# A change to a kernel

A Trainium2 kernel in raw Bass. Each change is traced through the code before it is run; then its result is given, and at the end why.

## The inputs

The reference program's inputs, by name, type and shape:

~~~text
x: float32 [50000, 128]
src: int32 [25000]
dst: int32 [25000]
edge_attr_16: float32 [25000, 16]
L0_gnn_W1: float32 [128, 256]
L0_gnn_b1: float32 [256]
L0_gnn_W2: float32 [256, 128]
L0_gnn_b2: float32 [128]
L1_gnn_w1l: float32 [128, 128]
L1_gnn_b1l: float32 [128]
L1_gnn_w1r: float32 [128, 128]
L1_gnn_w2l: float32 [128, 128]
L1_gnn_b2l: float32 [128]
L1_gnn_w2r: float32 [128, 128]
L2_gnn_lin_w: float32 [3, 128, 128]
L2_gnn_edge_w1: float32 [3, 16, 128]
L2_gnn_edge_b1: float32 [3, 128]
L2_gnn_edge_w2: float32 [3, 128, 128]
L2_gnn_edge_b2: float32 [3, 128]
L2_gnn_bias: float32 [3, 128]
L2_gnn_ln_w: float32 [3, 128]
L2_gnn_ln_b: float32 [3, 128]
L3_gnn_W_in: float32 [128, 128]
L3_gnn_a_src_in: float32 [2, 64]
L3_gnn_a_dst_in: float32 [2, 64]
L3_gnn_b_in: float32 [128]
L3_gnn_W_h: float32 [2, 128, 128]
L3_gnn_a_src_h: float32 [2, 2, 64]
L3_gnn_a_dst_h: float32 [2, 2, 64]
L3_gnn_b_h: float32 [2, 128]
L3_gnn_W_out: float32 [128, 128]
L3_gnn_a_src_out: float32 [2, 64]
L3_gnn_a_dst_out: float32 [2, 64]
L3_gnn_b_out: float32 [128]
~~~

## The kernel

This version passes the check below. Parts that the changes do not touch are left out, as marked.

~~~python
import concourse.bass as bass
from concourse import mybir
from contextlib import ExitStack
P = 128
N = 50000
E = 25000
D = 128
ED = 16
T = -(-E // P)
EP = T * P
QUADS = T // 4
QR = 4 * P
HALF = T // 2
NROW = EP + N
GW = D + 2
# ... lines 16 to 20 left out
KINDS = ["X", "C1", "C2", "S1", "S2", "LA", "LA", "LB", "GA", "GA", "GA", "GZ"]
class Steps:
    def __init__(self, sem, order, by=1, start=0, stages=KINDS, turns=QUADS):
        self.sem, self.order, self.by, self.start, self.stages, self.turns = sem, order, by, start, stages, turns
    def at(self, stage, turn, step=None):
        names = self.order.get(self.stages[stage], ())
        before = self.turns * sum(len(self.order.get(k, ())) for k in self.stages[:stage])
        k = 0 if step is None else names.index(step) + 1
        return turn * (self.by * len(names)) + (self.start + self.by * (before + k))
    def last(self, stage, turn, step):
        return self.at(stage, turn, step) - self.by * len(self.order[self.stages[stage]])
def gnn_program(nc, a, out):
    f32, i32 = mybir.dt.float32, mybir.dt.int32
    ALU, ACT, AX = mybir.AluOpType, mybir.ActivationFunctionType, mybir.AxisListType
    ds = bass.ds
    ctx = ExitStack()
    with ctx:
# ... lines 38 to 59 left out
        linw = sb("linw", [P, 3, D])
        ew1 = sb("ew1", [ED, 3, D])
# ... lines 62 to 66 left out
        WX = sb("WX", [P, 4, GW + 2])
        gb_c = sb("gb_c", [P, 4])
        b2_r, b2l_r, lnw_r, lnb_r, gout_r, c2_r = (
# ... lines 70 to 94 left out
        NV = sb("NV", [P, 4, T])
# ... lines 96 to 101 left out
        S = sb("S", [P, 4, P])
# ... lines 103 to 106 left out
        U = sb("U", [P, 4, D])
        GN = sb("GN", [P, 4, D])
        UT = sb("UT", [P, QR])
        OT = sb("OT", [P, QR])
        H1T = sb("H1T", [P, 2, QR])
        RO = sb("RO", [P, 4, GW])
# ... lines 113 to 115 left out
        sd, rs, nb = (sb(n, [P, 4]) for n in ("sd", "rs", "nb"))
# ... lines 117 to 119 left out
        eat = sb("eat", [ED, QR])
# ... lines 121 to 145 left out
        PS = ctx.enter_context(nc.psum_tensor("PS", [P, 8, 512], f32))
        def bank(b, w=D, k=4):
            return PS[:, b, 0:k * w].rearrange("p (j c) -> p j c", j=k)
        def pair(b, w=GW):
            return PS[:, b:b + 2, :].rearrange("p b (j c) -> p (b j) c", j=2)[:, :, 0:w]
        def wide(v, n):
            return v.unsqueeze(2).to_broadcast([v.shape[0], v.shape[1], n])
        def on4(v):
            return v.unsqueeze(1).to_broadcast([P, 4, D])
# ... lines 155 to 174 left out
        def psteps(name, order, by=1):
            return [Steps(sem(f"{name}{b}"), {"P": order}, by, 0, ["P"], PLAIN_TURNS) for b in (0, 1)]
# ... lines 177 to 183 left out
        q_st = {t: psteps(f"q_st{t}_", (t,), 16) for t in ("t1", "t2", "t3", "t4", "t8", "t9", "t10", "t11", "out")}
        AGG = ("C1", "C2", "S1", "S2", "LA", "LB", "GA", "GZ")
        four = ("t3", "t2", "t1", "t0")
        def steps(name, order, by=1, start=0):
            return Steps(sem(name), order, by, start)
        idxed = steps("idxed", {k: ("slots",) for k in KINDS})
        gat = [steps(f"gat{j}", {k: ("rows",) for k in KINDS}, 16) for j in range(4)]
# ... lines 191 to 197 left out
        eas = steps("eas", {k: ("attr",) for k in ("LA", "LB")}, 16)
        st_t = steps("st_t", {k: ("table",) for k in KINDS if k != "GZ"}, 16)
        st_x = steps("st_x", {k: ("rows",) for k in ("X", "C2", "S1", "S2", "LB")}, 16)
        st_o = [steps(f"st_o{j}", {"GZ": ("rows",)}, 16) for j in range(4)]
        vd = steps("vd", {
            "X": ("copy", "stats", "aggr", "rs", "nb"),
            "C1": ("own", "comb", "h1b"),
            "C2": ("own", "comb", "bias", "x", "stats", "aggr", "rs", "nb"),
            "S1": ("comb", "rB"),
            "S2": ("comb", "x", "stats", "aggr", "rs", "nb"),
            "LA": ("comb", "stats", "aggr", "rs", "nb"),
            "LB": ("comb", "stats", "aggr", "rs", "nb", "lnw", "lnb", "x", "stats2", "aggr2", "rs2", "nb2"),
            "GA": ("den", "comb", "dene", "rden", "norm"),
            "GZ": ("den", "comb", "dene", "rden", "norm", "bias", "x")})
        pd = steps("pd", {
            "C1": ("uT", "h1a", "h1b", "rows"), "S1": ("oT", "uT", "hT", "rA", "rB"), "S2": ("gT", "rows"),
# ... lines 214 to 222 stand in the diff
        m_p = Steps(sem("m_p"), {"mid": ("scan", "rowmax", "getmax", "rowown", "getown", "tile")}, 1, 0, ["mid"], 0)
        m_v = Steps(sem("m_v"), {"mid": ("es", "max", "maxes", "own", "owns", "power", "weights")}, 1, 0, ["mid"], 0)
        m_a = Steps(sem("m_a"), {"mid": ("exp",)}, 1, 0, ["mid"], 0)
        m_idx = sem("m_idx")
        ATTENTION = [s for s, k in enumerate(KINDS) if k in ("GA", "GZ")]
        OWN_SRC = {1: TAB[1], 2: TAB[2], 3: TAB[3], 4: SELF, 8: TAB[8], 9: TAB[9], 10: TAB[10], 11: TAB[11]}
        X_SRC = {2: XR[0], 4: XR[2], 7: XR[4], 11: XR[7]}
        X_DST = {0: XR[0], 2: XR[2], 3: SELF, 4: XR[4], 7: XR[7]}
        STAGES = list(enumerate(KINDS))
        LAST = QUADS - 1
        def quad_rows(t, Q):
            return t[ds(Q * QR, QR), :].rearrange("(j p) c -> p j c", p=P)
        def plain_rows(t, base):
            return t[ds(base, QR), :].rearrange("(p j) c -> p j c", j=4)
        def stage_stored(eng, s):
            for st in (st_t, st_x):
                if KINDS[s] in st.order:
                    eng.wait_ge(st.sem, st.at(s, LAST, st.order[KINDS[s]][-1]))
# ... lines 241 to 277 left out
        def attention_middle(dve, v, link, s):
# ... lines 279 to 283 left out
            dve.wait_ge(m_free.sem, m_free.at(s, LAST, "t0"))
            v.tensor_copy(ES[:, :, :], G[:, :, D:GW].rearrange("p t h -> p h t")).then_inc(m_v.sem, 1)
# ... lines 286 to 369 left out
        def _(sp):
# ... lines 371 to 383 left out
            with sp.Fori(0, LAST) as n:
                sp.wait_ge(e_tr, n)
                sp.dma_start(ea_in[:, :, :], ea[ds(n * QR, QR), :].rearrange("(p j) c -> p j c", j=4)).then_inc(e_ld, 16)
                alone(sp, (e_cp, n + 1))
                sp.dma_start(EAT[:, ds(n * QR, QR)], eat[:, :]).then_inc(e_st, 16)
            sp.dma_start(ea_last[0:(E - LAST * QR) // 4, :, :],
                         ea[LAST * QR:E, :].rearrange("(p j) c -> p j c", j=4)).then_inc(e_ld, 16)
            sp.wait_ge(e_cp, QUADS)
            sp.dma_start(EAT[:, LAST * QR:EP], eat[:, :]).then_inc(e_st, 16)
            sp.wait_ge(e_st, 16 * QUADS)
            def plain(m, bases):
# ... lines 395 to 397 left out
                def keep(name, tab, b, ready, rows, shift=EP):
# ... lines 399 to 401 left out
                    sp.dma_start(plain_rows(tab, bases[b] + shift), rows).then_inc(q_st[name][b].sem, 16)
                for b in (0, 1):
                    keep("t1", TAB[1], b, (q_a[b].sem, q_a[b].at(0, m, "g1")), PGN[b])
                for b in (0, 1):
                    keep("t2", TAB[2], b, (q_a[b].sem, q_a[b].at(0, m, "t1")), PRO[b][0][:, :, 0:D])
                for b in (0, 1):
                    keep("t3", TAB[3], b, (q_a[b].sem, q_a[b].at(0, m, "g2")), PGN[b])
                for b in (0, 1):
                    keep("t4", TAB[4], b, (q_a[b].sem, q_a[b].at(0, m, "rA")), PRO[b][1][:, :, 0:D])
# ... lines 411 to 421 left out
            for s, kind in STAGES:
                if s:
                    stage_stored(sp, s - 1)
                def quad(n):
                    return LAST - n if isinstance(n, int) else n * (-1) + LAST
                def load_attr(n):
                    alone(sp, (pd_e.sem, pd_e.at(s, n) if isinstance(n, int) and n == 0 else pd_e.last(s, n, "rT")))
                    sp.dma_start(eat[:, :], EAT[:, ds(quad(n) * QR, QR)]).then_inc(eas.sem, 16)
                def load(n):
                    first = isinstance(n, int) and n == 0
                    if kind in own.order:
                        used, step = {"C1": (vd, "own"), "C2": (vd, "own"), "S1": (pd, "oT")}.get(kind, (vd, "comb"))
                        sp.wait_ge(used.sem, used.at(s, n) if first else used.last(s, n, step))
                        w = GW if kind in hself.order else D
                        sp.dma_start(OWN[:, :, 0:w], quad_rows(OWN_SRC[s], quad(n))).then_inc(own.sem, 16)
# ... lines 437 to 480 stand in the diff
            g.memset(ident[:, :], 0.0).then_inc(c_pool, 1)
            g.iota(iota_row[:, :], [[1, P]], base=0, channel_multiplier=0,
                   allow_small_or_imprecise_dtypes=True).then_inc(c_pool, 1)
            g.memset(eps[:, :], LN_EPS).then_inc(c_pool, 1)
            g.memset(ones_row[:, :], 1.0).then_inc(c_pool, 1)
            pool.wait_ge(c_pool, 4)
            g.affine_select(out=ident[:, :], in_=ident[:, :], compare_op=ALU.not_equal, fill=1.0, base=0,
                            pattern=[[-1, P]], channel_multiplier=1).then_inc(c_pool, 1)
# ... lines 489 to 507 left out
            g.memset(GN[:, :, :], 0.0).then_inc(pd.sem, 4)
            pool.wait_ge(p_ready, 1)
            pool.wait_ge(p_fill, 16)
            with pool.Fori(0, QUADS) as n:
                for j in range(4):
                    pool.wait_ge(n_sc[j], n * 16)
                g.tensor_copy(idx_slot[:, 0:4], idx_dst[:, ds(n * 4, 4)]).then_inc(n_idx, 1)
                g.tensor_copy(node_slot[:, :, :], node_val[:, ds(n * 4, 4), :]).then_inc(n_val, 1)
# ... lines 516 to 522 left out
            with pool.Fori(0, QUADS) as n:
                g.tensor_copy(idx_slot[:, 0:4], idx_src[:, ds(n * 4, 4)]).then_inc(n_idx, 1)
# ... lines 525 to 530 left out
                g.tensor_copy(node_src[:, ds(n * 4, 4), :], node_slot[:, :, :]).then_inc(n_cp, 1)
                pool.wait_ge(n_cp, n + 1)
            def gather_quad(s, table, idx, w, n, half):
                Q4 = n * (-4) + 4 * LAST
# ... lines 535 to 538 left out
                g.tensor_copy(idx_slot[:, at:at + 4], idx[:, ds(Q4, 4)]).then_inc(idxed.sem, 1)
# ... lines 540 to 559 left out
            for s, kind in STAGES[1:]:
# ... lines 561 to 566 left out
                def messages(n):
                    Q4 = n * (-4) + 4 * LAST
# ... lines 569 to 571 left out
                    g.tensor_copy(G[:, ds(Q4, 4), D:GW],
                                  PT[:, 0:2, ds(Q4, 4)].rearrange("p h j -> p j h")).then_inc(mprod.sem, 1)
                def own_rows(n):
                    Q4 = n * (-4) + 4 * LAST
                    pool.wait_ge(own.sem, own.at(s, n, "rows"))
# ... lines 577 to 580 left out
                    if kind == "GZ":
                        for j in range(4):
                            pool.wait_ge(st_o[j].sem, st_o[j].at(s, n))
                        g.tensor_copy(idx_slot[:, 0:4], idx_dst[:, ds(Q4, 4)]).then_inc(m_idx, 1)
# ... lines 585 to 597 left out
        def _(dve):
# ... lines 599 to 700 left out
            def plain(m):
# ... lines 702 to 716 left out
                    dve.wait_ge(q_a[b].sem, q_a[b].at(0, m, "t1"))
# ... lines 718 to 735 left out
                for t, r, before in ((8, 0, "t2"), (9, 1, "t4"), (10, 0, "t8"), (11, 1, "t9")):
                    for b in (0, 1):
# ... lines 738 to 741 left out
                        v.tensor_copy(PRO[b][r], pair(4 * b + 2)).then_inc(q.sem, 1)
                for b in (0, 1):
                    q = q_v[b]
                    dve.wait_ge(q_a[b].sem, q_a[b].at(0, m, "g3"))
                    v.tensor_tensor(PXT[b], PXT[b], on4(gout_r[:, :]), ALU.add).then_inc(q.sem, 1)
# ... lines 747 to 762 left out
            v.tensor_scalar(te2[:, :], te2[:, :], -1.0, 1.0, ALU.mult, ALU.add).then_inc(p_va, 1)
# ... lines 764 to 770 left out
            def select(s, n, j):
                Q4 = n * (-4) + 4 * LAST
                weight = {"C": wgcn, "S": winv}.get(KINDS[s][0])
                dve.wait_ge(agg.sem, agg.last(s, n, f"t{0 if j == 3 else j}"))
                if j == 3:
                    v.tensor_tensor(LO[:, :, :], iota_row[0:1, :].unsqueeze(1).to_broadcast([1, 4, P]),
                                    wide(relL[:, ds(Q4, 4)], P), ALU.is_equal)
                if weight is None:
                    i = v.tensor_scalar(S[:, j, :], iota_row[:, :], rel[:, ds(Q4 + j, 1)], None, ALU.is_equal)
                else:
                    i = v.tensor_scalar(S[:, j, :], iota_row[:, :], rel[:, ds(Q4 + j, 1)], weight[:, ds(Q4 + j, 1)],
                                        ALU.is_equal, ALU.mult)
                i.then_inc(sel.sem, 1)
            def message(s, n, j):
                if j == 3:
                    dve.wait_ge(pd_e.sem, pd_e.at(s, n, "em"))
                dve.wait_ge(gat[j].sem, gat[j].at(s, n, "rows"))
                v.scalar_tensor_tensor(MP[:, j, 0:D], M[:, j, 0:D], wl2[:, ds(n * (-4) + (4 * LAST + j), 1)],
                                       bank(5)[:, j, :], ALU.mult, ALU.add).then_inc(mprod.sem, 1)
            def step(s, n, ins, name, *meanwhile):
                ins.then_inc(vd.sem, 1)
                for work in meanwhile:
                    work()
                alone(dve, (vd.sem, vd.at(s, n, name)))
# ... lines 795 to 803 left out
            def coef(s, n, k="", w1_=()):
                dve.wait_ge(ad.sem, ad.at(s, n, "sd" + k))
                step(s, n, v.reciprocal(rs[:, :], sd[:, :]), "rs" + k, *w1_)
                v.scalar_tensor_tensor(nb[:, :], mv[:, :, 0], -1.0, rs[:, :], ALU.mult, ALU.mult).then_inc(vd.sem, 1)
            def aggregated(s, n):
                dve.wait_ge(agg.sem, agg.at(s, n, "t0"))
                dve.wait_ge(carry.sem, carry.at(s, n, "t0"))
            A4ps = PS[:, 0:4, 0:D]
            def finish(s, kind, n, ahead):
                Q4 = n * (-4) + 4 * LAST
                s3, s2, s1, s0 = ahead
                if kind in ("C1", "C2"):
                    dve.wait_ge(own.sem, own.at(s, n, "rows"))
                    if kind == "C1":
                        dve.wait_ge(pd.sem, pd.last(s, n, "uT"))
                    else:
                        dve.wait_ge(st_x.sem, st_x.at(s, n))
                        dve.wait_ge(ad.sem, ad.at(s, n))
# ... lines 822 to 824 left out
                if kind == "C1":
                    v.tensor_tensor(U[:, :, :], A4ps, U[:, :, :], ALU.add).then_inc(vd.sem, 1)
                    for work in (s3, s2, s1, s0):
                        work()
                    dve.wait_ge(pd.sem, pd.at(s, n, "h1b"))
                    v.tensor_scalar(H1T[:, 1, :], PS[:, 6, :], b1[:, 1:2], 0.0, ALU.add, ALU.max).then_inc(vd.sem, 1)
                elif kind == "C2":
                    step(s, n, v.tensor_tensor(U[:, :, :], A4ps, U[:, :, :], ALU.add), "comb", s3)
                    step(s, n, v.tensor_tensor(U[:, :, :], U[:, :, :], on4(b2_r[:, :]), ALU.add), "bias", s2)
                    dve.wait_ge(xin.sem, xin.at(s, n, "rows"))
# ... lines 835 to 837 left out
                elif kind == "S1":
                    dve.wait_ge(pd.sem, pd.last(s, n, "uT"))
                    aggregated(s, n)
                    v.tensor_copy(U[:, :, :], A4ps).then_inc(vd.sem, 1)
                    for work in (s3, s2, s1, s0):
                        work()
                    dve.wait_ge(pd.sem, pd.at(s, n, "rB"))
                    dve.wait_ge(st_x.sem, st_x.at(s, n))
                    v.tensor_tensor(RB[:, :, :], bank(4), on4(b2l_r[:, :]), ALU.add).then_inc(vd.sem, 1)
                elif kind == "S2":
                    dve.wait_ge(own.sem, own.at(s, n, "rows"))
                    dve.wait_ge(st_x.sem, st_x.at(s, n))
                    dve.wait_ge(ad.sem, ad.last(s, n, "g"))
                    aggregated(s, n)
                    step(s, n, v.tensor_tensor(U[:, :, :], A4ps, OWN[:, :, 0:D], ALU.add), "comb", s3)
                    dve.wait_ge(xin.sem, xin.at(s, n, "rows"))
# ... lines 854 to 857 left out
                elif kind in ("LA", "LB"):
                    dve.wait_ge(ad.sem, ad.last(s, n, "n" if kind == "LA" else "g"))
# ... lines 860 to 865 left out
                else:
                    aggregated(s, n)
                    ps = PT[:, 2:4, ds(Q4, 4)].rearrange("p h j -> p j h")
                    v.tensor_tensor(den[:, :, :], PS[:, 0:4, D:GW], ps, ALU.add).then_inc(vd.sem, 1)
                    dve.wait_ge(hself.sem, hself.at(s, n, "own"))
                    if kind == "GA":
                        dve.wait_ge(pd.sem, pd.last(s, n, "uT"))
                    step(s, n, v.tensor_tensor(U[:, :, :], A4ps, OWN[:, :, 0:D], ALU.add), "comb", s3)
                    step(s, n, v.tensor_scalar_add(den[:, :, :], den[:, :, :], 1e-16), "dene", s2)
                    step(s, n, v.reciprocal(den[:, :, :], den[:, :, :]), "rden", s1)
                    for h in (0, 1):
                        uh = U[:, :, 64 * h:64 * h + 64]
                        i = v.tensor_tensor(uh, uh, wide(den[:, :, h], 64), ALU.mult)
                    if kind == "GA":
                        i.then_inc(vd.sem, 1)
                        s0()
                    else:
                        step(s, n, i, "norm", s0)
                        step(s, n, v.tensor_tensor(U[:, :, :], U[:, :, :], on4(gout_r[:, :]), ALU.add), "bias")
                        dve.wait_ge(xin.sem, xin.at(s, n, "rows"))
                        for j in range(4):
                            dve.wait_ge(st_o[j].sem, st_o[j].at(s, n))
# ... lines 888 to 894 stand in the diff
                sums(s, n, U, "2")
                coef(s, n, "2")
            for s, kind in STAGES:
                if kind == "X":
                    with dve.Fori(0, QUADS) as n:
                        for j in (3, 2, 1, 0):
                            dve.wait_ge(gat[j].sem, gat[j].at(s, n, "rows"))
                        dve.wait_ge(st_x.sem, st_x.at(s, n))
                        dve.wait_ge(ad.sem, ad.at(s, n))
                        step(s, n, v.tensor_copy(U[:, :, :], M[:, :, 0:D]), "copy")
                        sums(s, n, U)
                        coef(s, n)
                    continue
                if kind in hself.order:
                    with dve.Fori(0, QUADS) as n:
                        Q4 = n * (-4) + 4 * LAST
                        for j in (3, 2, 1, 0):
                            dve.wait_ge(gat[j].sem, gat[j].at(s, n, "rows"))
# ... lines 913 to 923 stand in the diff
                    select(s, 0, j)
                if kind in ("LA", "LB"):
                    for j in (3, 2, 1, 0):
                        message(s, 0, j)
                with dve.Fori(0, LAST) as n:
                    quad(n, True)
                quad(LAST, False)
        @block.tensor
        def _(pe):
            def turn(o, i):
                k = i.shape[0]
                return nc.tensor.transpose(o, i, ident[0:k, 0:k])
            def mm(o, l, r, start=True, stop=True):
                return nc.tensor.matmul(o, l, r, start=start, stop=stop)
# ... lines 938 to 964 left out
            pe.wait_ge(e_cp, LAST)
# ... lines 966 to 968 left out
            def turn4(o, rows):
                for j in range(4):
                    i = turn(o[:, P * j:P * j + P], rows[:, j, :])
                return i
            def rows4(o, hT, w):
                for j in range(4):
                    i = mm(o[:, j, :], hT[:, P * j:P * j + P], w)
                return i
            def plain(m):
                for b in (0, 1):
                    pe.wait_ge(q_v[b].sem, q_v[b].at(0, m))
                    pe.wait_ge(q_a[b].sem, q_a[b].at(0, m, "g1"))
                    turn4(PS[:, 4 * b], PGN[b]).then_inc(q_p[b].sem, 1)
                for b in (0, 1):
                    pe.wait_ge(q_a[b].sem, q_a[b].at(0, m, "gT1"))
                    mm(PS[:, 4 * b + 1], w1[:, 0:P], PTT[b]).then_inc(q_p[b].sem, 1)
                    mm(PS[:, 4 * b + 2], w1[:, P:2 * P], PTT[b]).then_inc(q_p[b].sem, 1)
# ... lines 986 to 992 left out
                for b in (0, 1):
                    pe.wait_ge(q_a[b].sem, q_a[b].at(0, m, "g2"))
                    turn4(PS[:, 4 * b], PGN[b]).then_inc(q_p[b].sem, 1)
                for b in (0, 1):
                    pe.wait_ge(q_a[b].sem, q_a[b].at(0, m, "gT2"))
                    mm(PS[:, 4 * b + 1], w1r[:, :], PTT[b]).then_inc(q_p[b].sem, 1)
                for b in (0, 1):
                    pe.wait_ge(q_a[b].sem, q_a[b].at(0, m, "h2"))
                    rows4(bank(4 * b + 2), PHT[b][:, 0, :], w2l[:, :]).then_inc(q_p[b].sem, 1)
                    rows4(bank(4 * b + 3), PHT[b][:, 0, :], w2r[:, :]).then_inc(q_p[b].sem, 1)
                for b in (0, 1):
                    pe.wait_ge(q_a[b].sem, q_a[b].at(0, m, "g3"))
                    turn4(PS[:, 4 * b], PGN[b]).then_inc(q_p[b].sem, 1)
                for l, hT, at in ((0, lambda b: PTT[b], "gT3"), (1, lambda b: PHT[b][:, 0, :], "h8"),
                                  (2, lambda b: PHT[b][:, 1, :], "h9"), (3, lambda b: PHT[b][:, 0, :], "h10")):
                    for b in (0, 1):
                        pe.wait_ge(q_a[b].sem, q_a[b].at(0, m, at))
                        if l < 3:
                            mm(PS[:, 4 * b + 1], WX[:, l, 0:D], hT(b)).then_inc(q_p[b].sem, 1)
                        if l:
                            pe.wait_ge(q_v[b].sem, q_v[b].at(0, m, f"r{7 + l}"))
                        rows4(pair(4 * b + 2), hT(b), WX[:, l, 0:GW]).then_inc(q_p[b].sem, 1)
            with pe.Fori(0, PLAIN_TURNS - 1) as m:
                plain(m)
# ... lines 1017 to 1026 stand in the diff
                for j in range(4):
                    i = mm(bank(5)[:, j, :], H1T[:, 0, P * j:P * j + P], ew2[:, l, :], False, j == 3)
                i.then_inc(pd_e.sem, 1)
            def tile(s, n, j):
                kind = KINDS[s]
                w = GW if kind in hself.order else D
                if j == 3:
                    if kind in hself.order:
                        pe.wait_ge(mprod.sem, mprod.at(s, n, "quad"))
                    pe.wait_ge(vd.sem, vd.last(s, n, "comb"))
                A = PS[:, j, 0:w]
                pe.wait_ge(sel.sem, sel.at(s, n, f"t{j}"))
                if kind in hself.order:
                    mm(A, S[:, j, :], G[:, ds(n * (-4) + (4 * LAST + j), 1), :].rearrange("p t c -> p (t c)"), True, False)
                elif kind in ("LA", "LB"):
                    pe.wait_ge(mprod.sem, mprod.at(s, n, f"t{j}"))
                    mm(A, S[:, j, :], MP[:, j, 0:D], True, False)
                else:
                    pe.wait_ge(gat[j].sem, gat[j].at(s, n, "rows"))
                    mm(A, S[:, j, :], M[:, j, 0:D], True, False).then_inc(m_free.sem, 1)
                pe.wait_ge(carry.sem, carry.at(s, n) + (3 - j))
                mm(A, LO[:, j, :], C[:, 0:w], False, True).then_inc(agg.sem, 1)
            def finish(s, kind, n, ahead):
                t3, t2, t1, t0 = ahead
# ... lines 1051 to 1054 left out
                if kind == "C1":
                    pe.wait_ge(vd.sem, vd.at(s, n, "comb"))
                    turn4(PS[:, 4], U).then_inc(pd.sem, 1)
                    t3()
                    pe.wait_ge(ad.sem, ad.at(s, n, "uT"))
                    mm(PS[:, 5, :], w1[:, 0:P], UT[:, :]).then_inc(pd.sem, 1)
                    mm(PS[:, 6, :], w1[:, P:2 * P], UT[:, :]).then_inc(pd.sem, 1)
                    t2()
                    pe.wait_ge(ad.sem, ad.at(s, n, "h1a"))
# ... lines 1064 to 1069 left out
                    i.then_inc(pd.sem, 1)
                    t0()
                elif kind == "C2":
                    for t in ahead:
                        t()
                elif kind == "S1":
                    pe.wait_ge(own.sem, own.at(s, n, "rows"))
                    turn4(PS[:, 5], OWN[:, :, 0:D]).then_inc(pd.sem, 1)
                    pe.wait_ge(vd.sem, vd.at(s, n, "comb"))
                    turn4(PS[:, 4], U).then_inc(pd.sem, 1)
                    t3()
                    pe.wait_ge(ad.sem, ad.at(s, n, "uT"))
                    mm(PS[:, 6, :], w1l[:, :], UT[:, :], True, False)
                    mm(PS[:, 6, :], w1r[:, :], OT[:, :], False, True).then_inc(pd.sem, 1)
                    t2()
                    pe.wait_ge(ad.sem, ad.at(s, n, "hT"))
                    rows4(bank(7), H1T[:, 0, :], w2l[:, :]).then_inc(pd.sem, 1)
# ... lines 1087 to 1099 stand in the diff
                    pe.wait_ge(ad.sem, ad.at(s, n, "n"))
                    turn4(PS[:, 6], GN).then_inc(pd.sem, 1)
                    t1()
                    pe.wait_ge(ad.sem, ad.at(s, n, "nT"))
# ... lines 1104 to 1116 stand in the diff
                    pe.wait_ge(vd.sem, vd.at(s, n, "norm"))
                    turn4(PS[:, 4], U).then_inc(pd.sem, 1)
                    t1()
                    pe.wait_ge(ad.sem, ad.at(s, n, "uT"))
                    half_rows(pair(6, GW + 2), OT[:, :], WX[:, s - 7, :], (0, 1))
# ... lines 1122 to 1148 stand in the diff
                return nc.scalar.activation(o, i, fn, **kw)
            nc.scalar.preload_act_table(ACT.Sqrt)
            act.wait_ge(c_pool, 5)
            with act.Fori(0, QUADS) as n:
                act.wait_ge(e_tr, n + 1)
                act.wait_ge(e_st, n * 16)
                f(eat[:, :].rearrange("c (p j) -> c j p", j=4),
                  PS[0:ED, 7, :].rearrange("c (j p) -> c j p", j=4), ACT.Copy).then_inc(e_cp, 1)
            act.wait_ge(p_va, 1)
            f(sd[:, 0:1], te4[:, 0:1], ACT.Sqrt, bias=eps[:, :]).then_inc(p_a, 1)
            act.wait_ge(c_load, LOADED)
            def norm(m, b, k, before):
                act.wait_ge(q_v[b].sem, q_v[b].at(0, m, f"aggr{k}"))
                f(PSD[b], PMV[b][:, :, 1], ACT.Sqrt, bias=eps[:, :]).then_inc(q_a[b].sem, 1)
            def apply(m, b, k, st):
                act.wait_ge(q_v[b].sem, q_v[b].at(0, m, f"nb{k}"))
# ... lines 1165 to 1168 left out
            def plain(m):
                for k in (1, 2, 3):
                    for b in (0, 1):
                        norm(m, b, k, None)
                    for b in (0, 1):
                        st = q_st["t1" if k == 2 else "t3"][b]
                        apply(m, b, k, (st.sem, st.at(0, m, st.order["P"][0]) if k > 1 else st.at(0, m)))
                    for b in (0, 1):
                        act.wait_ge(q_p[b].sem, q_p[b].at(0, m, f"gT{k}"))
                        f(PTT[b], PS[:, 4 * b, :], ACT.Copy).then_inc(q_a[b].sem, 1)
                    if k == 1:
                        for b in (0, 1):
                            act.wait_ge(q_p[b].sem, q_p[b].at(0, m, "h1a"))
                            f(PHT[b][:, 0, :], PS[:, 4 * b + 1, :], ACT.Relu, bias=b1[:, 0:1]).then_inc(q_a[b].sem, 1)
                        for b in (0, 1):
                            act.wait_ge(q_p[b].sem, q_p[b].at(0, m, "t1"))
                            st = q_st["t10"][b]
                            act.wait_ge(st.sem, st.at(0, m))
                            f(PRO[b][0][:, :, 0:D], bank(4 * b + 3), ACT.Copy).then_inc(q_a[b].sem, 1)
                    elif k == 2:
                        for b in (0, 1):
                            act.wait_ge(q_p[b].sem, q_p[b].at(0, m, "h2"))
                            f(PHT[b][:, 0, :], PS[:, 4 * b + 1, :], ACT.Relu, bias=b1l[:, 0:1]).then_inc(q_a[b].sem, 1)
                        for b in (0, 1):
                            act.wait_ge(q_p[b].sem, q_p[b].at(0, m, "rA"))
# ... lines 1194 to 1196 left out
                            f(PRO[b][1][:, :, 0:D], bank(4 * b + 2), ACT.Copy).then_inc(q_a[b].sem, 1)
                    else:
                        for l, name in ((0, "h8"), (1, "h9"), (2, "h10")):
                            for b in (0, 1):
                                act.wait_ge(q_p[b].sem, q_p[b].at(0, m, name))
                                f(PHT[b][:, l % 2, :], PS[:, 4 * b + 1, :], ACT.Relu,
                                  bias=gb_c[:, l:l + 1]).then_inc(q_a[b].sem, 1)
            with act.Fori(0, PLAIN_TURNS - 1) as m:
                plain(m)
            plain(PLAIN_TURNS - 1)
            act.wait_ge(p_va, 2)
            f(te3[:, :], te3[:, :], ACT.Sqrt)
            f(te4[:, :], te4[:, :], ACT.Sqrt).then_inc(p_a, 1)
# ... lines 1210 to 1219 stand in the diff
                f(H1T[:, 0, :], PS[:, 4, :], ACT.Relu, bias=eb1[:, s - 5:s - 4]).then_inc(ad_e.sem, 1)
            def carried(s, n, *tiles):
                w = GW if KINDS[s] in hself.order else D
                for j in tiles:
                    act.wait_ge(agg.sem, agg.at(s, n, f"t{j}"))
                    f(C[:, 0:w], PS[0:1, j, 0:w], ACT.Copy).then_inc(carry.sem, 1)
            def finish(s, kind, n, ahead):
                Q4 = n * (-4) + 4 * LAST
                def out_rows():
                    act.wait_ge(st_t.sem, st_t.at(s, n))
                    act.wait_ge(pd.sem, pd.at(s, n, "rA" if kind == "S1" else "rows"))
                    f(RO[:, :, 0:D], bank(7), ACT.Copy).then_inc(ad.sem, 1)
                if kind == "C2":
                    ahead(3, 2, 1, 0)
                    sqrts(s, n)
                    act.wait_ge(st_t.sem, st_t.at(s, n))
                    scaled(s, n, ACT.Relu)
                elif kind == "C1":
                    act.wait_ge(pd.sem, pd.at(s, n, "uT"))
                    f(UT[:, :], PS[:, 4, :], ACT.Copy).then_inc(ad.sem, 1)
                    ahead(3)
                    act.wait_ge(pd.sem, pd.at(s, n, "h1a"))
                    f(H1T[:, 0, :], PS[:, 5, :], ACT.Relu, bias=b1[:, 0:1]).then_inc(ad.sem, 1)
                    ahead(2, 1, 0)
                    out_rows()
                elif kind == "S1":
                    act.wait_ge(pd.sem, pd.at(s, n, "oT"))
                    f(OT[:, :], PS[:, 5, :], ACT.Copy).then_inc(ad.sem, 1)
                    act.wait_ge(pd.sem, pd.at(s, n, "uT"))
                    f(UT[:, :], PS[:, 4, :], ACT.Copy).then_inc(ad.sem, 1)
                    ahead(3)
                    act.wait_ge(pd.sem, pd.at(s, n, "hT"))
                    f(H1T[:, 0, :], PS[:, 6, :], ACT.Relu, bias=b1l[:, 0:1]).then_inc(ad.sem, 1)
                    ahead(2, 1, 0)
                    out_rows()
                elif kind == "S2":
# ... lines 1256 to 1282 stand in the diff
                    f(OT[:, :], PS[:, 4, :], ACT.Relu, bias=gb_c[:, s - 8:s - 7]).then_inc(ad.sem, 1)
# ... lines 1284 to 1295 stand in the diff
                        sqrts(s, n)
                        act.wait_ge(st_t.sem, st_t.at(s, n))
                        scaled(s, n, ACT.Relu)
# ... lines 1299 to 1314 stand in the diff
        "L2_gnn_bias", "L2_gnn_ln_w", "L2_gnn_ln_b", "L3_gnn_W_in", "L3_gnn_a_src_in", "L3_gnn_a_dst_in",
        "L3_gnn_b_in", "L3_gnn_W_h", "L3_gnn_a_src_h", "L3_gnn_a_dst_h", "L3_gnn_b_h", "L3_gnn_W_out",
        "L3_gnn_a_src_out", "L3_gnn_a_dst_out", "L3_gnn_b_out"]
def kernel(**inputs):
    import numpy as _np
    import concourse.bacc as _bacc
    from concourse.bass_utils import run_bass_kernel_spmd as _run
    nc = _bacc.Bacc("TRN2", target_bir_lowering=False, num_devices=1)
# ... lines 1323 to 1331 left out
~~~

## The check

Each version is built for the chip and then run in the instruction-level simulator with its race detector on. The run must end, and the outputs must be finite and agree with the reference within bounds. A version can fail by a data race, a semaphore race, a deadlock, NaN or inf, wrong values, a read of memory that it has not written, or a refusal by the build. The simulator fills memory that was never written with NaN and refuses most reads of bytes that still belong to an earlier tile.

## Change 1, to the kernel above

~~~diff
--- before.py
+++ after.py
@@ -214,9 +214,10 @@
             "LA": ("nT", "rows"), "LB": ("gT", "rows"), "GA": ("uT", "rows")}, 1, 4)
         ad = steps("ad", {
             "X": ("sd", "g"), "C1": ("uT", "h1a", "rows"), "C2": ("sd", "g"),
-            "S1": ("oT", "uT", "hT", "rA"), "S2": ("sd", "g", "gT", "rows"),
-            "LA": ("sd", "n", "nT", "rows"), "LB": ("sd", "n", "sd2", "g", "gT", "rows", "nv"),
+            "S1": ("oT", "uT", "hT", "rA"), "S2": ("sd", "g"),
+            "LA": ("sd", "n", "nT", "rows"), "LB": ("sd", "n", "sd2", "g"),
             "GA": ("uT", "rows", "nv")})
+        ad_t = steps("ad_t", {"S2": ("gT", "rows"), "LB": ("gT", "rows", "nv")})
         pd_e = steps("pd_e", {k: ("rT", "em") for k in ("LA", "LB")})
         ad_e = steps("ad_e", {k: ("rT",) for k in ("LA", "LB")})
         hself = steps("hself", {"GA": ("own",), "GZ": ("own",)})
@@ -437,44 +438,52 @@
                     if kind in xin.order:
                         sp.wait_ge(vd.sem, vd.at(s, n) if first else vd.last(s, n, "x"))
                         sp.dma_start(XIN[:, :, :], quad_rows(X_SRC[s], quad(n))).then_inc(xin.sem, 16)
-                def store(n):
+                def store_x(n):
                     xstep = {"X": "copy", "C2": "x", "S2": "x", "LB": "x"}.get(kind)
                     if xstep:
                         sp.wait_ge(vd.sem, vd.at(s, n, xstep))
                         sp.dma_start(quad_rows(X_DST[s], quad(n)), U[:, :, :]).then_inc(st_x.sem, 16)
+                def store(n):
                     astep, rows = {"X": ("g", GN[:, :, :]), "C2": ("g", GN[:, :, :]), "C1": ("rows", RO[:, :, 0:D]),
                                    "S1": ("rA", RO[:, :, 0:D]), "S2": ("rows", RO[:, :, 0:D]),
                                    "LA": ("rows", RO[:, :, 0:D]), "LB": ("rows", RO[:, :, :]),
                                    "GA": ("rows", RO[:, :, :])}[kind]
-                    sp.wait_ge(ad.sem, ad.at(s, n, astep))
+                    done = ad_t if kind in ad_t.order else ad
+                    sp.wait_ge(done.sem, done.at(s, n, astep))
                     sp.dma_start(quad_rows(TAB[s + 1], quad(n)), rows).then_inc(st_t.sem, 16)
                     if kind == "S1":
                         sp.wait_ge(vd.sem, vd.at(s, n, "rB"))
                         sp.dma_start(quad_rows(X_DST[s], quad(n)), RB[:, :, :]).then_inc(st_x.sem, 16)
                 if kind == "X":
                     with sp.Fori(0, QUADS) as n:
+                        store_x(n)
                         store(n)
                 elif kind == "GZ":
                     load(0)
                     with sp.Fori(0, LAST) as n:
                         load(n + 1)
-                elif kind in eas.order:
-                    load_attr(0)
-                    load_attr(1)
+                else:
+                    behind = kind in ad_t.order
+                    def turn(n):
+                        at = n if isinstance(n, int) else 1
+                        if kind in eas.order and at < LAST - 2:
+                            load_attr(n + 3)
+                        if at < LAST:
+                            load(n + 1)
+                        if behind and at:
+                            store(n - 1)
+                        store_x(n)
+                        if not behind or at == LAST:
+                            store(n)
+                    if kind in eas.order:
+                        for n in (0, 1, 2):
+                            load_attr(n)
                     load(0)
-                    with sp.Fori(0, LAST - 1) as n:
-                        load_attr(n + 2)
-                        load(n + 1)
-                        store(n)
-                    load(LAST)
-                    store(LAST - 1)
-                    store(LAST)
-                else:
-                    load(0)
-                    with sp.Fori(0, LAST) as n:
-                        load(n + 1)
-                        store(n)
-                    store(LAST)
+                    turn(0)
+                    with sp.Fori(1, LAST - 2) as n:
+                        turn(n)
+                    for n in (LAST - 2, LAST - 1, LAST):
+                        turn(n)
         @block.gpsimd
         def _(pool):
             g = nc.gpsimd
@@ -888,7 +897,7 @@
                         v.tensor_tensor(RO[:, :, 0:D], U[:, :, :], XIN[:, :, :], ALU.add).then_inc(vd.sem, 1)
             def finish_lb(s, n):
                 dve.wait_ge(ad.sem, ad.at(s, n, "n"))
-                step(s, n, v.tensor_tensor(U[:, :, :], GN[:, :, :], on4(lnw_r[:, :]), ALU.mult), "lnw")
+                step(s, n, v.tensor_tensor(U[:, :, :], U[:, :, :], on4(lnw_r[:, :]), ALU.mult), "lnw")
                 step(s, n, v.tensor_tensor(U[:, :, :], U[:, :, :], on4(lnb_r[:, :]), ALU.add), "lnb")
                 dve.wait_ge(xin.sem, xin.at(s, n, "rows"))
                 step(s, n, v.scalar_tensor_tensor(U[:, :, :], U[:, :, :], 0.0, XIN[:, :, :], ALU.max, ALU.add), "x")
@@ -913,11 +922,12 @@
                             v.tensor_copy(G[:, ds(Q4 + j, 1), :], M[:, j:j + 1, :]).then_inc(m_free.sem, 1)
                     attention_middle(dve, v, link, s)
                 def quad(n, more, s=s, kind=kind):
-                    finish(s, kind, n, [(lambda j=j: select(s, n + 1, j)) if more else (lambda: None)
-                                        for j in (3, 2, 1, 0)])
-                    if more and kind in ("LA", "LB"):
-                        for j in (3, 2, 1, 0):
-                            message(s, n + 1, j)
+                    def next_tile(j):
+                        if more:
+                            select(s, n + 1, j)
+                            if kind in ("LA", "LB"):
+                                message(s, n + 1, j)
+                    finish(s, kind, n, [lambda j=j: next_tile(j) for j in (3, 2, 1, 0)])
                     if kind == "LB":
                         finish_lb(s, n)
                 for j in (3, 2, 1, 0):
@@ -1017,10 +1027,11 @@
             plain(PLAIN_TURNS - 1)
             for b in (0, 1):
                 pe.wait_ge(q_v[b].sem, q_v[b].at(0, PLAIN_TURNS - 1, "xf"))
+            def edge_hidden(s, n):
+                pe.wait_ge(eas.sem, eas.at(s, n, "attr"))
+                mm(PS[:, 4, :], ew1[:, s - 5, :], eat[:, :]).then_inc(pd_e.sem, 1)
             def edge_terms(s, n):
                 l = s - 5
-                pe.wait_ge(eas.sem, eas.at(s, n, "attr"))
-                mm(PS[:, 4, :], ew1[:, l, :], eat[:, :]).then_inc(pd_e.sem, 1)
                 pe.wait_ge(ad_e.sem, ad_e.at(s, n, "rT"))
                 pe.wait_ge(mprod.sem, mprod.at(s, n))
                 mm(PS[:, 5, :], ones_row[:, :], eb2[0:1, l, :, :].rearrange("p j c -> p (j c)"), True, False)
@@ -1087,13 +1098,6 @@
                     t1()
                     rows4(bank(4), H1T[:, 0, :], w2r[:, :]).then_inc(pd.sem, 1)
                     t0()
-                elif kind == "S2":
-                    for t in ahead:
-                        t()
-                    pe.wait_ge(ad.sem, ad.at(s, n, "g"))
-                    turn4(PS[:, 4], GN).then_inc(pd.sem, 1)
-                    pe.wait_ge(ad.sem, ad.at(s, n, "gT"))
-                    rows4(bank(7), OT[:, :], linw[:, 0, :]).then_inc(pd.sem, 1)
                 elif kind == "LA":
                     t3()
                     t2()
@@ -1104,13 +1108,6 @@
                     half_rows(bank(7), OT[:, :], linw[:, s - 4, :], (0, 1))
                     t0()
                     half_rows(bank(7), OT[:, :], linw[:, s - 4, :], (2, 3)).then_inc(pd.sem, 1)
-                elif kind == "LB":
-                    for t in ahead:
-                        t()
-                    pe.wait_ge(ad.sem, ad.at(s, n, "g"))
-                    turn4(PS[:, 4], GN).then_inc(pd.sem, 1)
-                    pe.wait_ge(ad.sem, ad.at(s, n, "gT"))
-                    rows4(pair(6, GW + 2), OT[:, :], WX[:, 0, :]).then_inc(pd.sem, 1)
                 elif kind == "GA":
                     t3()
                     t2()
@@ -1122,27 +1119,60 @@
                     t0()
                     half_rows(pair(6, GW + 2), OT[:, :], WX[:, s - 7, :], (2, 3)).then_inc(pd.sem, 1)
                 else:
-                    for t in ahead:
-                        t()
+                    t3()
+                    t2()
+                    t1()
+                    t0()
+            def tail_turn(s, n):
+                pe.wait_ge(ad.sem, ad.at(s, n, "g"))
+                turn4(PS[:, 4], GN).then_inc(pd.sem, 1)
+            def tail_rows(s, n):
+                pe.wait_ge(ad_t.sem, ad_t.at(s, n, "gT"))
+                if KINDS[s] == "S2":
+                    rows4(bank(7), OT[:, :], linw[:, 0, :]).then_inc(pd.sem, 1)
+                else:
+                    rows4(pair(6, GW + 2), OT[:, :], WX[:, 0, :]).then_inc(pd.sem, 1)
             for s, kind in STAGES:
                 if kind == "X":
                     continue
                 pe.wait_ge(vd.sem, vd.at(s, 0))
                 pe.wait_ge(ad.sem, ad.at(s, 0))
+                pe.wait_ge(ad_t.sem, ad_t.at(s, 0))
                 if kind in hself.order:
                     attention_turns(pe, turn, s)
-                def quad(n, more, s=s, kind=kind):
-                    if more and kind in ("LA", "LB"):
-                        edge_terms(s, n + 1)
-                    finish(s, kind, n, [(lambda j=j: tile(s, n + 1, j)) if more else (lambda: None)
-                                        for j in (3, 2, 1, 0)])
+                def quad(n, s=s, kind=kind):
+                    at = n if isinstance(n, int) else 1
+                    edge = kind in ("LA", "LB")
+                    def next_tile(j):
+                        if at < LAST:
+                            tile(s, n + 1, j)
+                            if j == 3 and edge and at < LAST - 1:
+                                edge_terms(s, n + 2)
+                            if j == 2 and kind in ad_t.order and at:
+                                tail_rows(s, n - 1)
+                    if edge and at < LAST - 1:
+                        edge_hidden(s, n + 2)
+                    if kind in ad_t.order and at:
+                        tail_turn(s, n - 1)
+                    finish(s, kind, n, [lambda j=j: next_tile(j) for j in (3, 2, 1, 0)])
+                    if kind in ad_t.order and at == LAST:
+                        tail_rows(s, n - 1)
+                        tail_turn(s, n)
+                        tail_rows(s, n)
                 if kind in ("LA", "LB"):
+                    edge_hidden(s, 0)
                     edge_terms(s, 0)
-                for j in (3, 2, 1, 0):
+                    edge_hidden(s, 1)
+                tile(s, 0, 3)
+                if kind in ("LA", "LB"):
+                    edge_terms(s, 1)
+                for j in (2, 1, 0):
                     tile(s, 0, j)
-                with pe.Fori(0, LAST) as n:
-                    quad(n, True)
-                quad(LAST, False)
+                quad(0)
+                with pe.Fori(1, LAST - 1) as n:
+                    quad(n)
+                quad(LAST - 1)
+                quad(LAST)
         @block.scalar
         def _(act):
             def f(o, i, fn, **kw):
@@ -1210,10 +1240,10 @@
             def sqrts(s, n, k=""):
                 act.wait_ge(vd.sem, vd.at(s, n, "aggr" + k))
                 f(sd[:, :], mv[:, :, 1], ACT.Sqrt, bias=eps[:, :]).then_inc(ad.sem, 1)
-            def scaled(s, n, fn, k=""):
+            def scaled(s, n, fn, k="", to=GN):
                 act.wait_ge(vd.sem, vd.at(s, n, "nb" + k))
                 for j in range(4):
-                    i = f(GN[:, j, :], U[:, j, :], fn, scale=rs[:, j:j + 1], bias=nb[:, j:j + 1])
+                    i = f(to[:, j, :], U[:, j, :], fn, scale=rs[:, j:j + 1], bias=nb[:, j:j + 1])
                 i.then_inc(ad.sem, 1)
             def edge_relu(s, n):
                 act.wait_ge(pd_e.sem, pd_e.at(s, n, "rT"))
@@ -1256,27 +1286,24 @@
                     ahead(3, 2, 1, 0)
                     sqrts(s, n)
                     scaled(s, n, ACT.Relu)
-                    act.wait_ge(pd.sem, pd.at(s, n, "gT"))
-                    f(OT[:, :], PS[:, 4, :], ACT.Copy).then_inc(ad.sem, 1)
-                    out_rows()
                 elif kind == "LA":
                     l = s - 5
+                    ahead(3)
                     sqrts(s, n)
+                    ahead(2)
                     scaled(s, n, ACT.Identity)
-                    ahead(3, 2)
                     act.wait_ge(pd.sem, pd.at(s, n, "nT"))
                     f(OT[:, :], PS[:, 6, :], ACT.Relu, scale=lnw_c[:, l:l + 1],
                       bias=lnb_c[:, l:l + 1]).then_inc(ad.sem, 1)
                     ahead(1, 0)
                     out_rows()
                 elif kind == "LB":
+                    ahead(3)
                     sqrts(s, n)
-                    scaled(s, n, ACT.Identity)
-                    ahead(3, 2, 1, 0)
+                    scaled(s, n, ACT.Identity, "", U)
+                    ahead(2, 1, 0)
                     sqrts(s, n, "2")
                     scaled(s, n, ACT.Relu, "2")
-                    act.wait_ge(pd.sem, pd.at(s, n, "gT"))
-                    f(OT[:, :], PS[:, 4, :], ACT.Copy).then_inc(ad.sem, 1)
                 elif kind == "GA":
                     ahead(3, 2)
                     act.wait_ge(pd.sem, pd.at(s, n, "uT"))
@@ -1284,12 +1311,25 @@
                     ahead(1, 0)
                 else:
                     ahead(3, 2, 1, 0)
-                if kind in ("LB", "GA"):
+                if kind == "GA":
+                    attention_rows(s, n, ad)
+            def attention_rows(s, n, done):
+                Q4 = n * (-4) + 4 * LAST
+                act.wait_ge(st_t.sem, st_t.at(s, n))
+                act.wait_ge(pd.sem, pd.at(s, n, "rows"))
+                f(RO[:, :, :], pair(6), ACT.Copy).then_inc(done.sem, 1)
+                f(NV[:, :, ds(Q4, 4)].rearrange("p k j -> p j k"), pair(6, GW + 2)[:, :, D:GW + 2],
+                  ACT.Copy).then_inc(done.sem, 1)
+            def tail_turned(s, n):
+                act.wait_ge(pd.sem, pd.at(s, n, "gT"))
+                f(OT[:, :], PS[:, 4, :], ACT.Copy).then_inc(ad_t.sem, 1)
+            def tail_out(s, n):
+                if KINDS[s] == "S2":
                     act.wait_ge(st_t.sem, st_t.at(s, n))
                     act.wait_ge(pd.sem, pd.at(s, n, "rows"))
-                    f(RO[:, :, :], pair(6), ACT.Copy).then_inc(ad.sem, 1)
-                    f(NV[:, :, ds(Q4, 4)].rearrange("p k j -> p j k"), pair(6, GW + 2)[:, :, D:GW + 2],
-                      ACT.Copy).then_inc(ad.sem, 1)
+                    f(RO[:, :, 0:D], bank(7), ACT.Copy).then_inc(ad_t.sem, 1)
+                else:
+                    attention_rows(s, n, ad_t)
             for s, kind in STAGES:
                 if kind == "X":
                     with act.Fori(0, QUADS) as n:
@@ -1299,16 +1339,34 @@
                     continue
                 if kind in hself.order:
                     attention_exp(act, f, s)
-                def quad(n, more, s=s, kind=kind):
-                    if more and kind in ("LA", "LB"):
-                        edge_relu(s, n + 1)
-                    finish(s, kind, n, (lambda *tiles: carried(s, n + 1, *tiles)) if more else (lambda *tiles: None))
+                def quad(n, s=s, kind=kind):
+                    at = n if isinstance(n, int) else 1
+                    edge = kind in ("LA", "LB")
+                    behind = kind in ad_t.order
+                    def next_tiles(*tiles):
+                        for j in tiles:
+                            if at < LAST:
+                                carried(s, n + 1, j)
+                            if j == 2 and behind and 0 < at < LAST:
+                                tail_out(s, n - 1)
+                    if edge and at < LAST - 1:
+                        edge_relu(s, n + 2)
+                    if behind and at:
+                        tail_turned(s, n - 1)
+                    finish(s, kind, n, next_tiles)
+                    if behind and at == LAST:
+                        tail_out(s, n - 1)
+                        tail_turned(s, n)
+                        tail_out(s, n)
                 if kind in ("LA", "LB"):
                     edge_relu(s, 0)
+                    edge_relu(s, 1)
                 carried(s, 0, 3, 2, 1, 0)
-                with act.Fori(0, LAST) as n:
-                    quad(n, True)
-                quad(LAST, False)
+                quad(0)
+                with act.Fori(1, LAST - 1) as n:
+                    quad(n)
+                quad(LAST - 1)
+                quad(LAST)
 _INS = ["x", "src", "dst", "edge_attr_16", "L0_gnn_W1", "L0_gnn_b1", "L0_gnn_W2", "L0_gnn_b2",
         "L1_gnn_w1l", "L1_gnn_b1l", "L1_gnn_w1r", "L1_gnn_w2l", "L1_gnn_b2l", "L1_gnn_w2r",
         "L2_gnn_lin_w", "L2_gnn_edge_w1", "L2_gnn_edge_b1", "L2_gnn_edge_w2", "L2_gnn_edge_b2",
~~~

### Trace

1. Hunks in order.
   - `ad` loses the S2 and LB tail steps and LA is unchanged. A new semaphore `ad_t` holds S2 `gT, rows` and LB `gT, rows, nv`.
   - SP: `store` is split into `store_x` and `store`. S2 and LB store the table one turn late, and attributes load three turns ahead (`eat`, `U`, `RO`, `st_x`, `st_t`, `eas`).
   - DVE `finish_lb`: operand `GN` becomes `U`. `next_tile` joins `select` and `message` (`S`, `MP`, bank 5).
   - PE: `edge_hidden` (bank 4, `pd_e` `rT`) is split from `edge_terms` (bank 5, `em`). The S2 and LB tails become `tail_turn` (bank 4, `GN`, `pd`) and `tail_rows` (banks 7 or 6-7, `OT`), one turn late. Edge work runs two turns ahead.
   - ACT: `scaled` gains `to`. LA and LB are reordered. `attention_rows`, `tail_turned` and `tail_out` are new, and `edge_relu` runs two turns ahead (`H1T[:, 0, :]`, `OT`, `RO`, `NV`).

2. Trip counts. `T` = 196, `QUADS` = 49, `LAST` = 48. The PE runs `quad(0)`, then n = 1..46 in the loop, then 47 and 48. With `at` = 1 in the loop, `edge_hidden(s, n + 2)` reaches 48 at n = 46, and 47 and 48 add none. SP: turn 0 loads attribute 3, the loop n = 1..45 loads 4..48, and turns 46..48 load none. All 49 are loaded and consumed once. This closes on `at < LAST - 2` and `at < LAST - 1`.

3. Order of `pd_e`: is it still rT, em per turn? Prologue: rT(0), em(0), rT(1), then `tile(s, 0, 3)`, em(1). Quad 0: rT(2), then em(2) inside `next_tile(3)`. The sequence alternates, so the counts `at(s, n, "rT")` and `at(s, n, "em")` are right.

4. Does the prologue deadlock? SP `load_attr(2)` waits for `pd_e.last(s, 2, "rT")`, which is rT(1). The PE gives it after `edge_terms(0)`, which needs `edge_relu(s, 0)` and an `mprod` start count only. `edge_terms(1)` waits for `mprod.at(s, 1)`, the four messages of turn 0, which DVE issues before its first `finish`. Turn 0 on SP waits for rT(2), given at the head of PE quad 0 once `eas` of turn 2 has landed. No cycle appears.

5. LA in quad 0. PE: `tile(s, 1, 3)`, then `edge_terms(2)`, waiting for all messages of turn 1. ACT: `ahead(3)`, then `sqrts`, then `ahead(2)`, so `sd` does not need tile 2. DVE's `rs` needs only `sd`. The exact places of DVE's four `meanwhile` calls in LA are left out, but `coef` itself waits for `sd` alone. No cycle shows in the printed lines.

6. SP with late stores. Turn n: `load(n + 1)`, `store(n - 1)`, `store_x(n)`. `store(n - 1)` needs `ad_t` rows(n-1), from `tail_out(s, n - 1)` in ACT quad n after `carried` of tile 2. That needs PE `tile(n + 1, 2)`, which needs comb(n) and its `select`, not comb(n+1). So `store_x(n)` can go ahead before DVE needs `st_x` for turn n+1.

7. `GN`: turn n's `scaled` must not overwrite rows that `tail_turn(n - 1)` still reads. ACT runs `tail_turned(s, n - 1)`, with `pd.at(s, n - 1, "gT")`, before `finish(n)`. That increment is on the last transpose, and the Trainium skill's TensorE page says matmuls complete in program order. Closed. In LB the first `scaled` writes `U` instead and `finish_lb` reads `U` after `ad` "n"; ACT reads and writes the same element positions.

8. `OT` and banks 6-7. `tail_turned(n)` rewrites `OT` after gT(n), which the PE issues after `tail_rows(n - 1)`. `tail_rows(n)` waits for `ad_t` gT(n), which ACT issues after `tail_out(n - 1)` has read banks 6-7. ACT's queue is strict FIFO and the increment comes on completion of the later instruction. Closed.

9. `H1T[:, 0, :]`: `edge_relu(n + 2)` waits for rT(n+2), behind the `edge_terms(n + 1)` matmuls in PE order. Closed on that queue order. Bank 5: `edge_terms(n + 2)` waits for `mprod.at(s, n + 2)`, so the messages of turn n+1 have read it.

10. Bank 4 is now shared within one LB turn by two producers. Does anything separate them? PE quad n, in order:
    - `edge_hidden(s, n + 2)`: `mm(PS[:, 4, :], ew1[...], eat[:, :]).then_inc(pd_e.sem, 1)`;
    - `tail_turn(s, n - 1)`: `pe.wait_ge(ad.sem, ad.at(s, n, "g"))` for n-1, then `turn4(PS[:, 4], GN)`.

    The reader of the first is ACT `edge_relu(s, n + 2)`: `f(H1T[:, 0, :], PS[:, 4, :], ACT.Relu, ...).then_inc(ad_e.sem, 1)`.

11. Trip n = 1 of LB (s = 7). The PE writes the hidden term of turn 3 into bank 4, then waits for g(0). ACT gave g(0) at the end of its quad 0, by `scaled(s, n, ACT.Relu, "2")`. ACT's `edge_relu(s, 3)` comes after that, at the head of its quad 1. So the count that releases the transposes is always older than the read it would have to cover.

12. Could another wait close it? The only PE wait on `ad_e` is in `edge_terms`: `pe.wait_ge(ad_e.sem, ad_e.at(s, n, "rT"))`. For turn 3 it comes inside `next_tile(3)`, after `tail_turn(s, 0)`. The `ad_e` wait already passed covers turn 2 only. `edge_hidden`, `tail_turn` and the waits of `edge_relu` are printed whole. ACT then waits for gT(0) in `tail_turned`, but that follows its own `edge_relu`. Nothing orders ACT's read of bank 4 with the four transposes.

13. The effect: TensorE writes the bank and partitions that ScalarE reads, with only `pd_e` rT(3) ordering the first write before the read. The PSUM page of the Trainium skill says such a same-bank, same-quadrant overlap is a collision and is not arbitrated. If the transposes win, the ReLU also takes transposed `GN` rows in place of the hidden term. This recurs for n = 1..46.

14. Is the opposite direction covered? `tail_turn(n - 1)` into bank 4 is read by `tail_turned`, and the PE waits for `ad_t` gT in `tail_rows(n - 1)` before the next `edge_hidden`. That side is ordered. S2 has tails but no edge work, and LA has edge work but no tail, so LB alone meets the conflict. LA's next `edge_hidden` follows the `ad_e` wait of `edge_terms`.

15. `NV` in LB is now signalled on `ad_t`. Its consumer's waits before GA are partly in lines left out, so nothing is concluded there.

16. Weighing. Counts, stores, `GN`, `OT` and banks 5-7 hold. The unordered pair in bank 4, `edge_relu(s, n + 2)` against `tail_turn(s, n - 1)`, exists on every schedule from LB's turn 1. Wrong values could follow, but the access race comes first. The forecast is a data race on PSUM bank 4.

Verdict before the run: it fails with a data race (chance of passing: 4 in 100).

### Result

The version failed with a data race.

~~~text
PsumBankConflict: PSUM bank conflict (core 0): PE WRITE(PS) and the earlier Activation READ(PS) both use PSUM bank 4, partitions 0-31, and nothing orders them: the earlier instruction is Activation instruction #5660 and engine PE is only synchronized with Activation instructions through #5659.
Prior Instruction I-9368 : ACT Activation wait:S[pd_e]>=R[Activation_tmp_9365] out=[dt.float32@H1T_set:[[1024, 128], [1, 512]]] in=[dt.float32@PS_set+2048:[[4096, 128], [1, 512]], dt.float32@eb1_set+2:[[3, 128], [1, 1]], 1, 0] func=ActivationFunctionType.Relu  update:S[ad_e]++1
Current Instruction I-7426 :  PE Matmult wait:S[ad]>=R[PE_tmp_7423] out=[dt.float32@PS_set+2048:[[4096, 128], [1, 128]]] in=[dt.float32@ident_set:[[128, 128], [1, 128]], dt.float32@GN_set:[[512, 128], [1, 128]]] start_tensor_calc=True stop_tensor_calc=True is_transpose=True tile_size=(128, 128) tile_position=(0, 0) 
~~~

## Trying a fix

Steps 10 to 12 already found this fault. I-9368 is `edge_relu(s, n + 2)` reading bank 4, instruction #5660; I-7426 is the first transpose of `tail_turn(s, n - 1)`, whose `ad` wait covers ACT only through #5659. The transposes need the matching `ad_e` count.

~~~diff
--- before.py
+++ after.py
@@ -1153,4 +1153,6 @@
                     if edge and at < LAST - 1:
                         edge_hidden(s, n + 2)
+                        if kind in ad_t.order and at:
+                            pe.wait_ge(ad_e.sem, ad_e.at(s, n + 2, "rT"))
                     if kind in ad_t.order and at:
                         tail_turn(s, n - 1)
~~~

The wait puts the bank 4 read of turn n+2 before the transposes for n = 1..46; turns 47 and 48 add no hidden term. ACT gives that count at the head of quad n, needing only rT(n+2) and its finished quad n-1, which g(n-1) already required, so no cycle appears. No count changes. The remaining risk is a second fault in LB or a later stage, such as a reader of `NV` in lines left out, that this race hid. Chance of passing: 76 in 100.

The patched version passed the check.

The run confirms that the `ad_e` wait orders the read before LB's transposes for n = 1..46 and that no second fault shows in this check; it was not run on a chip. It cures the fault. The price is that the PE holds those transposes, and what it issues after them, until the ReLU has read bank 4; they were never free to run beside that read. The tail could instead precede the hidden term on both engines, with `edge_hidden` held by `ad_t` gT of turn n - 1, untested.

## Why change 1 failed

The deciding rule is in the message and the Trainium skill's PSUM page: TensorE writing a bank and quadrant that ScalarE reads collides, unarbitrated. The old LB tail used the same bank, but in quad n `edge_terms(s, n + 1)` waited for `ad_e` of turn n + 1 before the tail of turn n. A chip is exposed too: error 1004 and wrong data (not run).

The trace in hindsight. Steps 10 to 12 decided it and hold. Recounted: 49 quads, PE loop 1..46, SP loop 1..45, attributes and hidden terms up to turn 48, conflict for n = 1..46. Step 13's transposed values in the ReLU were not run. Steps 5 and 15 rested partly on left-out lines; the patched version, which differs only in one wait in LB, settles both doubts for the simulator, as it does the prologue and late-store doubts of steps 4 and 6.

To carry over. When pipelining places a second producer in a PSUM bank between a first producer and its reader's acknowledgement, check that some wait ahead of the second write covers that read, not merely the instruction before it.
